# First raw-Bass version of the whole graph layer: score pass, three-head attention pass, two GRU cells and layer norm

A Trainium2 kernel in raw Bass, reviewed for correctness before it was run.

## The reference

~~~python
import numpy as np
import jax
import jax.numpy as jnp
def _softmax(x, axis=-1):
    return jax.nn.softmax(x, axis=axis)
def _gelu(x):
    return jax.nn.gelu(x, approximate=True)
def _silu(x):
    return jax.nn.silu(x)
def _sigmoid(x):
    return jax.nn.sigmoid(x)
def _layernorm(x, axis=-1, eps=1e-05):
    m = jnp.mean(x, axis=axis, keepdims=True)
    v = jnp.var(x, axis=axis, keepdims=True)
    return (x - m) / jnp.sqrt(v + eps)
def _scatter_add(tgt, idx, src, axis=0):
    return tgt.at[idx].add(src)
def _segment_sum(src, seg, n):
    return jax.ops.segment_sum(src, seg, n)
kernel_name = 'mk_adj_resnorm_d1_adj_r2_7f86a3'
def setup_inputs(seed: int=0):
    np.random.seed(seed)
    _w = jnp.asarray
    def _rec_inputs():
        import jax
        import jax.numpy as jnp
        _gk = jax.random.key(seed)
        x = -0.000929 + 1 * jax.random.normal(jax.random.fold_in(_gk, 1), (4096, 128), jnp.float32)
        _a = jax.random.bernoulli(jax.random.fold_in(_gk, 2), 0.000976562, (4096, 4096))
        _a = jnp.logical_or(_a, jnp.eye(4096, dtype=bool))
        _af = _a.astype(jnp.float32)
        _af = _af * jax.random.uniform(jax.random.fold_in(_gk, 3), (4096, 4096), jnp.float32, 0.05, 1)
        adj = _af
        return (x, adj)
    x, adj = _rec_inputs()
    def _L0_gnn_setup():
        import jax, jax.numpy as jnp
        import numpy as np
        N, H, HEADS = (2048, 128, 3)
        ALPHA = 0.2
        NEG_INF = -9000000000000000.0
        def _sign_adj(key, n, density):
            k1, k2 = jax.random.split(key)
            mask = jax.random.uniform(k1, (n, n)) < density
            sign = jnp.where(jax.random.uniform(k2, (n, n)) < 0.5, -1.0, 1.0)
            adj = jnp.where(mask, sign, 0.0).astype(jnp.float32)
            idx = jnp.arange(n)
            return adj.at[idx, idx].set(1.0)
        def _gru_cell(x, hstate, Wih, Whh, bih, bhh):
            gi = x @ Wih.T + bih
            gh = hstate @ Whh.T + bhh
            ir, iz, inn = jnp.split(gi, 3, axis=1)
            hr, hz, hn = jnp.split(gh, 3, axis=1)
            r = jax.nn.sigmoid(ir + hr)
            z = jax.nn.sigmoid(iz + hz)
            n = jnp.tanh(inn + r * hn)
            return (1.0 - z) * n + z * hstate
        def _gat_head(h, node_adj, edge_adj, W, a):
            hW = h @ W
            hp = (node_adj > 0).astype(hW.dtype) @ hW
            hm = (node_adj < 0).astype(hW.dtype) @ hW
            e_plus = jax.nn.leaky_relu(jnp.concatenate([hp, hm], axis=1) @ a, ALPHA)[:, 0]
            e_minus = jax.nn.leaky_relu(jnp.concatenate([hm, hp], axis=1) @ a, ALPHA)[:, 0]
            att = jnp.where(edge_adj > 0, e_plus[None, :], NEG_INF)
            att = jnp.where(edge_adj < 0, e_minus[None, :], att)
            att = jax.nn.softmax(att, axis=1)
            return att * edge_adj @ hW
        key = jax.random.key(seed)
        ks = jax.random.split(key, 16)
        std = 0.01
        gain = 1.414
        return {'h': jax.random.normal(ks[0], (N, H), jnp.float32), 'node_adj': _sign_adj(ks[1], N, 0.005), 'edge_adj': _sign_adj(ks[2], N, 0.005), 'gat_W': jax.random.normal(ks[3], (HEADS, H, H), jnp.float32) * (gain / np.sqrt(H, dtype=np.float32)), 'gat_a': jax.random.normal(ks[4], (HEADS, 2 * H, 1), jnp.float32) * 0.1, 'edge_Wih': jax.random.normal(ks[5], (3 * H, H), jnp.float32) * std, 'edge_Whh': jax.random.normal(ks[6], (3 * H, H), jnp.float32) * std, 'edge_bih': jnp.zeros((3 * H,), jnp.float32), 'edge_bhh': jnp.zeros((3 * H,), jnp.float32), 'node_Wih': jax.random.normal(ks[7], (3 * H, H), jnp.float32) * std, 'node_Whh': jax.random.normal(ks[8], (3 * H, H), jnp.float32) * std, 'node_bih': jnp.zeros((3 * H,), jnp.float32), 'node_bhh': jnp.zeros((3 * H,), jnp.float32)}
    _L0_gnn_all = _L0_gnn_setup()
    _L0_gnn_in = {k: v for k, v in _L0_gnn_all.items() if k in ('gat_W', 'gat_a', 'edge_Wih', 'edge_Whh', 'edge_bih', 'edge_bhh', 'node_Wih', 'node_Whh', 'node_bih', 'node_bhh')}
    del _L0_gnn_all
    return {'x': x, 'adj': adj, 'L0_gnn_gat_W': _L0_gnn_in['gat_W'], 'L0_gnn_gat_a': _L0_gnn_in['gat_a'], 'L0_gnn_edge_Wih': _L0_gnn_in['edge_Wih'], 'L0_gnn_edge_Whh': _L0_gnn_in['edge_Whh'], 'L0_gnn_edge_bih': _L0_gnn_in['edge_bih'], 'L0_gnn_edge_bhh': _L0_gnn_in['edge_bhh'], 'L0_gnn_node_Wih': _L0_gnn_in['node_Wih'], 'L0_gnn_node_Whh': _L0_gnn_in['node_Whh'], 'L0_gnn_node_bih': _L0_gnn_in['node_bih'], 'L0_gnn_node_bhh': _L0_gnn_in['node_bhh']}
def reference(x, adj, L0_gnn_gat_W, L0_gnn_gat_a, L0_gnn_edge_Wih, L0_gnn_edge_Whh, L0_gnn_edge_bih, L0_gnn_edge_bhh, L0_gnn_node_Wih, L0_gnn_node_Whh, L0_gnn_node_bih, L0_gnn_node_bhh):
    import jax
    import jax.numpy as jnp
    def _L0_gnn_ref(h, node_adj, edge_adj, gat_W, gat_a, edge_Wih, edge_Whh, edge_bih, edge_bhh, node_Wih, node_Whh, node_bih, node_bhh):
        import jax, jax.numpy as jnp
        import numpy as np
        N, H, HEADS = (2048, 128, 3)
        ALPHA = 0.2
        NEG_INF = -9000000000000000.0
        def _sign_adj(key, n, density):
            k1, k2 = jax.random.split(key)
            mask = jax.random.uniform(k1, (n, n)) < density
            sign = jnp.where(jax.random.uniform(k2, (n, n)) < 0.5, -1.0, 1.0)
            adj = jnp.where(mask, sign, 0.0).astype(jnp.float32)
            idx = jnp.arange(n)
            return adj.at[idx, idx].set(1.0)
        def _gru_cell(x, hstate, Wih, Whh, bih, bhh):
            gi = x @ Wih.T + bih
            gh = hstate @ Whh.T + bhh
            ir, iz, inn = jnp.split(gi, 3, axis=1)
            hr, hz, hn = jnp.split(gh, 3, axis=1)
            r = jax.nn.sigmoid(ir + hr)
            z = jax.nn.sigmoid(iz + hz)
            n = jnp.tanh(inn + r * hn)
            return (1.0 - z) * n + z * hstate
        def _gat_head(h, node_adj, edge_adj, W, a):
            hW = h @ W
            hp = (node_adj > 0).astype(hW.dtype) @ hW
            hm = (node_adj < 0).astype(hW.dtype) @ hW
            e_plus = jax.nn.leaky_relu(jnp.concatenate([hp, hm], axis=1) @ a, ALPHA)[:, 0]
            e_minus = jax.nn.leaky_relu(jnp.concatenate([hm, hp], axis=1) @ a, ALPHA)[:, 0]
            att = jnp.where(edge_adj > 0, e_plus[None, :], NEG_INF)
            att = jnp.where(edge_adj < 0, e_minus[None, :], att)
            att = jax.nn.softmax(att, axis=1)
            return att * edge_adj @ hW
        dn = jnp.diag(node_adj)
        de = jnp.diag(edge_adj)
        idx = jnp.arange(node_adj.shape[0])
        node_adj_norm = node_adj.at[idx, idx].add(-dn)
        edge_adj_norm = edge_adj.at[idx, idx].add(-de)
        node_support = node_adj_norm @ h
        edge_output = _gru_cell(node_support, h, edge_Wih, edge_Whh, edge_bih, edge_bhh)
        edge_support = _gat_head(h, node_adj_norm, edge_adj_norm, gat_W[0], gat_a[0])
        for i in range(1, HEADS):
            edge_support = edge_support + _gat_head(h, node_adj_norm, edge_adj_norm, gat_W[i], gat_a[i])
        edge_support = edge_support / HEADS
        node_output = _gru_cell(edge_support, h, node_Wih, node_Whh, node_bih, node_bhh)
        return de[:, None] * edge_output + dn[:, None] * node_output
    x = _layernorm(x + _L0_gnn_ref(x, adj, adj, L0_gnn_gat_W, L0_gnn_gat_a, L0_gnn_edge_Wih, L0_gnn_edge_Whh, L0_gnn_edge_bih, L0_gnn_edge_bhh, L0_gnn_node_Wih, L0_gnn_node_Whh, L0_gnn_node_bih, L0_gnn_node_bhh), axis=-1)
    return x
_drawn_inputs = setup_inputs
def setup_inputs(seed=0):
    import zlib
    import numpy as np
    out = dict(_drawn_inputs(seed))
    spreads = {'L0_gnn_edge_bih': (0.0, 0.402),
     'L0_gnn_edge_bhh': (0.0, 0.685),
     'L0_gnn_node_bih': (0.0, 0.434),
     'L0_gnn_node_bhh': (0.0, 0.667)}
    factors = {'L0_gnn_gat_W': 6.808,
     'L0_gnn_gat_a': 8.0,
     'L0_gnn_edge_Whh': 4.176,
     'L0_gnn_node_Wih': 6.795,
     'L0_gnn_node_Whh': 4.154}
    for name, (base, spread) in spreads.items():
        noise = np.random.default_rng([zlib.crc32(name.encode()), seed]).standard_normal(out[name].shape)
        drawn = base * np.exp(spread * noise) if base else spread * noise
        out[name] = jnp.asarray(drawn.astype(out[name].dtype))
    for name, factor in factors.items():
        out[name] = (out[name] * factor).astype(out[name].dtype)
    return out
~~~

## The kernel

A first version; none has passed the check yet.

The kernel computes the signed-graph attention layer, both GRU cells, the residual and the layer norm for 4096 nodes on one core, with hand-written semaphores and per-engine loops. A first pass over transposed adjacency blocks gives the node support and six leaky-ReLU scores per node, which go to DRAM and return as broadcast rows. A second pass builds each head's masked softmax over full rows, transposes the weights on the tensor engine and aggregates x before the head weight is applied. A last pass evaluates both GRU cells from one two-bank PSUM accumulation, with sigmoid written through tanh, and normalises all rows at the end.

~~~python
import numpy as np
from contextlib import ExitStack
import concourse.bass as bass
import concourse.mybir as mybir
P = 128
N = 4096
T = N // P
HEADS = 3
G3 = 3 * P
ALPHA = 0.2
NEG_INF = -9.0e15
EPS = 1e-5
fp32 = mybir.dt.float32
ALU = mybir.AluOpType
ACT = mybir.ActivationFunctionType
AX = mybir.AxisListType
def build(nc, d, out):
    ctx = ExitStack()
    with ctx:
        def sb(name, shape, dt=fp32):
            return ctx.enter_context(nc.sbuf_tensor(name, shape, dt))
        def pb(name, shape, dt=fp32):
            return ctx.enter_context(nc.psum_tensor(name, shape, dt))
        def sem(name):
            return ctx.enter_context(nc.semaphore(name))
        e_dram = nc.dram_tensor("e_rows", (2 * HEADS, N), fp32, kind="Internal").ap()
        X = sb("X", [P, T, P])
        XT = sb("XT", [P, N])
        ST = sb("ST", [P, N])
        NST = sb("NST", [P, N])
        E6 = sb("E6", [P, T, 2 * HEADS])
        diag = sb("diag", [P, T])
        W = sb("W", [P, HEADS, P])
        WT = sb("WT", [P, HEADS, P])
        a12 = sb("a12", [P, 2 * HEADS])
        U = sb("U", [P, 4 * HEADS])
        Wi = sb("Wi", [P, 2, G3])
        Wh = sb("Wh", [P, 2, G3])
        bias = sb("bias", [1, 2, 4 * P])
        braw = sb("braw", [1, 4, G3])
        ones = sb("ones", [P, P])
        ident = sb("ident", [P, P])
        off = sb("off", [P, P])
        eps = sb("eps", [P, 1])
        gA = sb("gA", [P, N])
        gB = sb("gB", [P, N])
        gC = sb("gC", [P, N])
        gEp = sb("gEp", [P, N])
        gEm = sb("gEm", [P, N])
        gW = sb("gW", [P, N])
        gH = sb("gH", [P, 2 * P])
        gN = sb("gN", [P, HEADS, P])
        gmx = sb("gmx", [P, 4])
        gH2 = sb("gH2", [P, 2 * HEADS])
        cur = sb("cur", [P, 3, P])
        th = sb("th", [P, 2, 2 * P])
        nn = sb("nn", [P, 2, P])
        gg = sb("gg", [P, 2, P])
        st6 = sb("st6", [P, 6])
        mv = sb("mv", [P, T, 2])
        mvc = sb("mvc", [P, 2])
        yc = sb("yc", [P, P])
        rstd = sb("rstd", [P, T])
        Y = sb("Y", [P, T, P])
        B = [pb(f"B{i}", [P, 4 * P]) for i in range(6)]
        GRU = pb("GRU", [P, 2, 4 * P])
        s_load = sem("s_load")
        s_c = sem("s_c")
        s_cb = sem("s_cb")
        s_u = sem("s_u")
        s_ue = sem("s_ue")
        block = ctx.enter_context(nc.Block())
        g = {k: sem("g_" + k) for k in (
            "at", "off", "off2", "pm", "mm", "ev", "e", "ed", "eg", "a", "aoff", "ep", "att", "mx",
            "ex", "w", "tr", "cp", "num", "nev", "sup", "sev", "chain")}
        f = {k: sem("f_" + k) for k in ("cur", "gates", "tanh", "pre", "n", "y", "chain", "sq", "rstd", "out", "norm")}
        LOADS = 16 * 11
        @block.sync
        def _(sp):
            with nc.allow_non_contiguous_dma(reason="small"):
                sp.dma_start(X[:, :, :], d["x"].rearrange("(t p) f -> p t f", p=P)).then_inc(s_load, 16)
                sp.dma_start(XT[:, :], d["xT"]).then_inc(s_load, 16)
                sp.dma_start(W[:, :, :], d["gatW"]).then_inc(s_load, 16)
                sp.dma_start(WT[:, :, :], d["gatWT"]).then_inc(s_load, 16)
                sp.dma_start(a12[:, :], d["a12"]).then_inc(s_load, 16)
                sp.dma_start(diag[:, :], d["diag"]).then_inc(s_load, 16)
                sp.dma_start(Wi[:, :, :], d["Wi"]).then_inc(s_load, 16)
                sp.dma_start(Wh[:, :, :], d["Wh"]).then_inc(s_load, 16)
                sp.dma_start(braw[0:1, :, :], d["b"]).then_inc(s_load, 16)
                sp.dma_start(ident[:, :], d["ident"]).then_inc(s_load, 16)
                sp.dma_start(off[:, :], d["off"]).then_inc(s_load, 16)
            adjT = d["adjT"].rearrange("(j p) i -> p j i", p=P)
            with sp.Fori(0, T) as t:
                sp.wait_ge(g["mm"], t)
                sp.dma_start(gA[:, :].rearrange("p (j i) -> p j i", i=P), adjT[:, :, bass.ds(t * P, P)]).then_inc(g["at"], 16)
            sp.wait_ge(g["ed"], T)
            with nc.allow_non_contiguous_dma(reason="the scores as rows"):
                for k in range(2 * HEADS):
                    sp.dma_start(e_dram[k, :].rearrange("(t p) -> p t", p=P), E6[:, :, k]).then_inc(g["eg"], 16)
            sp.wait_ge(g["eg"], 16 * 2 * HEADS)
            with sp.Fori(0, T) as t:
                sp.wait_ge(g["w"], t * HEADS)
                sp.dma_start(gA[:, :], d["adj"][bass.ds(t * P, P), :]).then_inc(g["a"], 16)
                for h in range(HEADS):
                    sp.wait_ge(g["att"], t * HEADS + h)
                    sp.dma_start(gEp[:, :], e_dram[h:h + 1, :].to_broadcast([P, N])).then_inc(g["ep"], 16)
                    sp.dma_start(gEm[:, :], e_dram[HEADS + h:HEADS + h + 1, :].to_broadcast([P, N])).then_inc(g["ep"], 16)
            sp.wait_ge(f["norm"], 1)
            sp.dma_start(out.rearrange("(t p) f -> p t f", p=P), Y[:, :, :]).then_inc(f["out"], 16)
            sp.wait_ge(f["out"], 16)
        @block.gpsimd
        def _(pool):
            nc.gpsimd.memset(ones[:, :], 1.0).then_inc(s_c, 1)
            nc.gpsimd.memset(eps[:, :], EPS).then_inc(s_c, 1)
        def final_pe(pe, i):
            pe.wait_ge(f["cur"], i + 1)
            pe.wait_ge(f["pre"], i)
            for k in range(2):
                ps = GRU[:, k, :]
                nc.tensor.matmul(ps, ones[0:1, :], bias[0:1, k, :], start=True, stop=False)
                nc.tensor.matmul(ps[:, 0:G3], cur[:, k, :], Wi[:, k, :], start=False, stop=False)
                nc.tensor.matmul(ps[:, 0:2 * P], cur[:, 2, :], Wh[:, k, 0:2 * P], start=False, stop=False)
                last = nc.tensor.matmul(ps[:, G3:], cur[:, 2, :], Wh[:, k, 2 * P:], start=False, stop=True)
            last.then_inc(f["gates"], 1)
        def final_act(act, i):
            act.wait_ge(f["gates"], i + 1)
            nc.scalar.activation(th[:, :, :], GRU[:, :, 0:2 * P], ACT.Tanh, scale=0.5).then_inc(f["tanh"], 1)
            act.wait_ge(f["pre"], i + 1)
            nc.scalar.activation(nn[:, :, :], gg[:, :, :], ACT.Tanh).then_inc(f["n"], 1)
        CH = 8
        def final_dve(dve, i):
            xt = X[:, bass.ds(i, 1), :]
            c = [0]
            def link(ins):
                ins.then_inc(f["chain"], 1)
                c[0] += 1
                dve.wait_ge(f["chain"], i * CH + c[0])
            dve.wait_ge(f["tanh"], i + 1)
            link(nc.vector.scalar_tensor_tensor(gg[:, :, :], th[:, :, 0:P], 1.0, GRU[:, :, G3:], ALU.add, ALU.mult))
            nc.vector.scalar_tensor_tensor(gg[:, :, :], gg[:, :, :], 0.5, GRU[:, :, 2 * P:G3], ALU.mult, ALU.add).then_inc(f["pre"], 1)
            dve.wait_ge(f["n"], i + 1)
            link(nc.vector.tensor_tensor(gg[:, :, :], xt.to_broadcast([P, 2, P]), nn[:, :, :], ALU.subtract))
            link(nc.vector.scalar_tensor_tensor(gg[:, :, :], th[:, :, P:], 1.0, gg[:, :, :], ALU.add, ALU.mult))
            link(nc.vector.scalar_tensor_tensor(gg[:, :, :], gg[:, :, :], 0.5, nn[:, :, :], ALU.mult, ALU.add))
            link(nc.vector.tensor_tensor(gg[:, 0, :], gg[:, 0, :], gg[:, 1, :], ALU.add))
            link(nc.vector.scalar_tensor_tensor(yc[:, :], gg[:, 0, :], diag[:, bass.ds(i, 1)],
                                                xt.rearrange("p a f -> p (a f)"), ALU.mult, ALU.add))
            link(nc.vector.bn_stats(st6[:, :], yc[:, :]))
            nc.vector.tensor_copy(Y[:, bass.ds(i, 1), :].rearrange("p a f -> p (a f)"), yc[:, :])
            link(nc.vector.bn_aggr(mvc[:, :], st6[:, :]))
            assert c[0] == CH
            nc.vector.tensor_copy(mv[:, bass.ds(i, 1), :].rearrange("p a f -> p (a f)"), mvc[:, :]).then_inc(f["y"], 1)
        @block.vector
        def _(dve):
            dve.wait_ge(s_load, LOADS)
            c = [0]
            for k in range(2):
                nc.vector.tensor_tensor(bias[0:1, k, 0:2 * P], braw[0:1, 2 * k, 0:2 * P], braw[0:1, 2 * k + 1, 0:2 * P], ALU.add)
                nc.vector.tensor_copy(bias[0:1, k, 2 * P:G3], braw[0:1, 2 * k, 2 * P:])
                last = nc.vector.tensor_copy(bias[0:1, k, G3:], braw[0:1, 2 * k + 1, 2 * P:])
            last.then_inc(s_cb, 1)
            dve.wait_ge(s_u, 1)
            for k, o in ((0, 0), (3, 3), (6, 3), (9, 0)):
                last = nc.vector.tensor_copy(U[:, k:k + 3], B[4][:, o:o + 3])
            last.then_inc(s_ue, 1)
            with dve.Fori(0, T) as t:
                dve.wait_ge(g["at"], 16 * (t + 1))
                blk = gA[:, bass.ds(t * P, P)]
                nc.vector.tensor_tensor(blk, blk, off[:, :], ALU.mult).then_inc(g["off"], 1)
                dve.wait_ge(g["off"], t + 1)
                nc.vector.tensor_scalar(gB[:, :], gA[:, :], 0.0, None, ALU.is_gt)
                nc.vector.tensor_scalar(gC[:, :], gA[:, :], 0.0, None, ALU.is_lt).then_inc(g["pm"], 1)
                dve.wait_ge(g["e"], t + 1)
                nc.vector.tensor_scalar(gH2[:, :], B[4][:, 0:6], ALPHA, None, ALU.mult).then_inc(g["off2"], 1)
                dve.wait_ge(g["off2"], t + 1)
                nc.vector.tensor_tensor(E6[:, bass.ds(t, 1), :].rearrange("p a f -> p (a f)"), B[4][:, 0:6], gH2[:, :], ALU.max).then_inc(g["ed"], 1)
            with dve.Fori(0, T) as t:
                dve.wait_ge(g["a"], 16 * (t + 1))
                blk = gA[:, bass.ds(t * P, P)]
                nc.vector.tensor_tensor(blk, blk, off[:, :], ALU.mult).then_inc(g["aoff"], 1)
                dve.wait_ge(g["aoff"], t + 1)
                for h in range(HEADS):
                    i = t * HEADS + h
                    c = [0]
                    def link(ins):
                        ins.then_inc(g["chain"], 1)
                        c[0] += 1
                        dve.wait_ge(g["chain"], i * 5 + c[0])
                    dve.wait_ge(g["ep"], 32 * (i + 1))
                    dve.wait_ge(g["tr"], 8 * i)
                    link(nc.vector.scalar_tensor_tensor(gB[:, :], gA[:, :], 0.0, gEp[:, :], ALU.is_gt, ALU.mult))
                    link(nc.vector.scalar_tensor_tensor(gC[:, :], gA[:, :], 0.0, gEm[:, :], ALU.is_lt, ALU.mult))
                    nc.vector.tensor_tensor(gB[:, :], gB[:, :], gC[:, :], ALU.add).then_inc(g["att"], 1)
                    dve.wait_ge(g["att"], i + 1)
                    link(nc.vector.tensor_scalar(gC[:, :], gA[:, :], 0.0, NEG_INF, ALU.is_equal, ALU.mult))
                    link(nc.vector.tensor_tensor(gB[:, :], gB[:, :], gC[:, :], ALU.add))
                    nc.vector.tensor_reduce(gmx[:, 1:2], gB[:, :], AX.X, ALU.max, negate=True).then_inc(g["mx"], 1)
                    dve.wait_ge(g["ex"], i + 1)
                    link(nc.vector.reciprocal(gmx[:, 3:4], gmx[:, 2:3]))
                    nc.vector.scalar_tensor_tensor(gB[:, :], gB[:, :], gmx[:, 3:4], gA[:, :], ALU.mult, ALU.mult).then_inc(g["w"], 1)
            with dve.Fori(0, T) as t:
                dve.wait_ge(f["gates"], t)
                dve.wait_ge(g["sev"], T)
                for k, src in enumerate((ST, NST, XT)):
                    last = nc.vector.tensor_copy(cur[:, k, :], src[:, bass.ds(t * P, P)])
                last.then_inc(f["cur"], 1)
                final_dve(dve, t)
            dve.wait_ge(f["sq"], 1)
            nc.vector.reciprocal(rstd[:, :], rstd[:, :]).then_inc(f["rstd"], 1)
            dve.wait_ge(f["rstd"], 1)
            for t in range(T):
                last = nc.vector.tensor_scalar(Y[:, t, :], Y[:, t, :], mv[:, t, 0:1], rstd[:, t:t + 1], ALU.subtract, ALU.mult)
            last.then_inc(f["norm"], 1)
        @block.scalar
        def _(act):
            with act.Fori(0, T) as t:
                act.wait_ge(g["mm"], t + 1)
                nc.scalar.activation(ST[:, bass.ds(t * P, P)], B[0][:, 0:P], ACT.Copy)
                nc.scalar.activation(gH[:, :], B[0][:, P:G3], ACT.Copy).then_inc(g["ev"], 1)
            with act.Fori(0, T) as t:
                for h in range(HEADS):
                    i = t * HEADS + h
                    act.wait_ge(g["mx"], i + 1)
                    nc.scalar.activation(gB[:, :], gB[:, :], ACT.Exp, bias=gmx[:, 1:2], accum_out=gmx[:, 2:3]).then_inc(g["ex"], 1)
                    for q in range(8):
                        act.wait_ge(g["tr"], 8 * i + q + 1)
                        nc.scalar.activation(gW[:, q * 512:(q + 1) * 512], B[q % 2][:, :], ACT.Copy).then_inc(g["cp"], 1)
                    act.wait_ge(g["num"], i + 1)
                    nc.scalar.activation(gN[:, h, :], B[2][:, 0:P], ACT.Copy).then_inc(g["nev"], 1)
                act.wait_ge(g["sup"], t + 1)
                nc.scalar.activation(NST[:, bass.ds(t * P, P)], B[3][:, 0:P], ACT.Copy, scale=1.0 / HEADS).then_inc(g["sev"], 1)
            with act.Fori(0, T) as t:
                final_act(act, t)
            act.wait_ge(f["y"], T)
            nc.scalar.activation(rstd[:, :], mv[:, :, 1], ACT.Sqrt, bias=eps[:, 0:1]).then_inc(f["sq"], 1)
        @block.tensor
        def _(pe):
            pe.wait_ge(s_load, LOADS)
            pe.wait_ge(s_c, 2)
            for h in range(HEADS):
                for k in range(2):
                    last = nc.tensor.matmul(B[4][:, 3 * k + h:3 * k + h + 1], WT[:, h, :], a12[:, 3 * k + h:3 * k + h + 1], start=True, stop=True)
            last.then_inc(s_u, 1)
            pe.wait_ge(s_ue, 1)
            pe.wait_ge(s_cb, 1)
            with pe.Fori(0, T) as t:
                pe.wait_ge(g["pm"], t + 1)
                pe.wait_ge(g["ev"], t)
                for k, src in enumerate((gA, gB, gC)):
                    for j in range(T):
                        last = nc.tensor.matmul(B[0][:, k * P:(k + 1) * P], X[:, j, :], src[:, j * P:(j + 1) * P], start=(j == 0), stop=(j == T - 1))
                last.then_inc(g["mm"], 1)
                pe.wait_ge(g["ev"], t + 1)
                pe.wait_ge(g["ed"], t)
                nc.tensor.matmul(B[4][:, 0:6], gH[:, 0:P], U[:, 0:6], start=True, stop=False)
                nc.tensor.matmul(B[4][:, 0:6], gH[:, P:], U[:, 6:12], start=False, stop=True).then_inc(g["e"], 1)
            with pe.Fori(0, T) as t:
                for h in range(HEADS):
                    i = t * HEADS + h
                    pe.wait_ge(g["w"], i + 1)
                    for q in range(8):
                        if q < 2:
                            pe.wait_ge(g["cp"], 8 * i)
                        else:
                            pe.wait_ge(g["cp"], 8 * i + q - 1)
                        for j in range(4):
                            last = nc.tensor.transpose(B[q % 2][:, j * P:(j + 1) * P], gB[:, (4 * q + j) * P:(4 * q + j + 1) * P], ident[:, :])
                        last.then_inc(g["tr"], 1)
                    pe.wait_ge(g["cp"], 8 * i + 8)
                    pe.wait_ge(g["nev"], i)
                    for j in range(T):
                        last = nc.tensor.matmul(B[2][:, 0:P], X[:, j, :], gW[:, j * P:(j + 1) * P], start=(j == 0), stop=(j == T - 1))
                    last.then_inc(g["num"], 1)
                pe.wait_ge(g["nev"], (t + 1) * HEADS)
                pe.wait_ge(g["sev"], t)
                for h in range(HEADS):
                    last = nc.tensor.matmul(B[3][:, 0:P], W[:, h, :], gN[:, h, :], start=(h == 0), stop=(h == HEADS - 1))
                last.then_inc(g["sup"], 1)
            with pe.Fori(0, T) as t:
                final_pe(pe, t)
def kernel(x, adj, L0_gnn_gat_W, L0_gnn_gat_a, L0_gnn_edge_Wih, L0_gnn_edge_Whh, L0_gnn_edge_bih, L0_gnn_edge_bhh,
           L0_gnn_node_Wih, L0_gnn_node_Whh, L0_gnn_node_bih, L0_gnn_node_bhh):
    import concourse.bacc as _bacc
    from concourse.bass_utils import run_bass_kernel_spmd as _run
    c = np.ascontiguousarray
    x, adj = np.asarray(x), np.asarray(adj)
    w, a = np.asarray(L0_gnn_gat_W), np.asarray(L0_gnn_gat_a)
    side = lambda e, n: c(np.stack([np.asarray(e).T, np.asarray(n).T], axis=1))
    arrays = {
        "x": c(x), "xT": c(x.T), "adj": c(adj), "adjT": c(adj.T),
        "diag": c(np.diagonal(adj).reshape(T, P).T),
        "gatW": c(w.transpose(1, 0, 2)), "gatWT": c(w.transpose(2, 0, 1)),
        "a12": c(a.reshape(HEADS, 2, P).transpose(2, 1, 0).reshape(P, 2 * HEADS)),
        "Wi": side(L0_gnn_edge_Wih, L0_gnn_node_Wih), "Wh": side(L0_gnn_edge_Whh, L0_gnn_node_Whh),
        "b": c(np.stack([np.asarray(v) for v in (L0_gnn_edge_bih, L0_gnn_edge_bhh, L0_gnn_node_bih, L0_gnn_node_bhh)])[None]),
        "ident": np.eye(P, dtype=np.float32), "off": 1 - np.eye(P, dtype=np.float32),
    }
    nc = _bacc.Bacc("TRN2", target_bir_lowering=False, num_devices=1)
    d = {k: nc.dram_tensor("in_" + k, v.shape, mybir.dt.from_np(v.dtype), kind="ExternalInput").ap() for k, v in arrays.items()}
    out = nc.dram_tensor("out", (N, P), fp32, kind="ExternalOutput").ap()
    build(nc, d, out)
    r = _run(nc, [{"in_" + k: v for k, v in arrays.items()}], core_ids=[0])
    return r.results[0]["out"]
~~~

## The check

The check is the build for the chip, then a run in the instruction-level simulator with its race detector on. The run must end, and the outputs must be finite and agree with the reference within bounds. The ways it can end:

A. it passes
B. a data race: two accesses to the same memory (SBUF, PSUM or DRAM) that nothing orders, a PSUM bank conflict among them
C. a semaphore race: a wait that different increments can meet, or an increment or clear that is not ordered with a wait and can change what the wait sees
D. deadlock or hang: instructions wait on each other for ever, whether the build finds the cycle, the simulator stops, or the run times out
E. NaN or inf turns up in an output or on the way
F. wrong values: finite, but they differ from the reference by more than the check allows
G. a read of memory that was never written or still holds another tile's data, or an access out of bounds
H. the build refuses the kernel: no space, an operand or instruction that the hardware rules do not allow, or a check of the builder such as low-precision accumulation
I. the chip stops the program with an error

## The review, before the run

**Space.** The eleven [128, 4096] fp32 buffers take 180,224 bytes per partition and the rest about 31,124, so about 211,350 in all. The Trainium skill's SBUF page leaves about 208 KiB (212,992), so it fits with roughly 1.5 KiB spare. PSUM is six single banks plus two for `GRU`, exactly eight.

**Pass 1.**
- `gA`: the load of trip t waits `g["mm"] >= t`. PE reaches `mm` only after `pm`, so DVE and PE have both finished reading.
- `gB`, `gC`: rewritten only after `at`, which follows PE's reads.
- `B[0]`: PE waits `g["ev"], t` before rewriting it.
- `gH`: ACT rewrites it after the next `mm`, which follows the score matmuls in PE order.
- `B[4]`: the U columns are guarded by `s_ue`, later trips by `g["ed"], t`. `gH2` is ordered through `e`.
- Three groups share bank `B[0]`, but each is finished before the next `start`, and clearing bits does not erase data.

**Scores through DRAM.** Six stores are followed by `wait_ge(g["eg"], 96)`, the full total, before any broadcast read. `ed >= T` also frees `gA` for pass 2.

**Pass 2, with i = 3t + h.**
- `gA` is reloaded after `w >= 3t`. Its only pass-2 readers are on DVE, ending with the instruction that increments `w`.
- `gEp`/`gEm` are reloaded after `att >= i`. DVE waits 32(i+1), both DMAs in full, and no later `ep` DMA can start before that.
- `gB` passes DVE → ACT (`mx`) → DVE (`ex`) → PE (`w`) → DVE (`tr >= 8i`). PE increments `tr` eight times per head, so 8i means every earlier transpose is done.
- `B[q % 2]`: chunk q needs chunk q−2 copied, which is cp = 8i+q−1, the value waited on. Chunks 0 and 1 wait for 8i.
- `gW` is overwritten only after ACT has waited `num`.
- `B[2]` is guarded by `nev >= i` and `B[3]` by `sev >= t`. `gN` is rewritten after the next `num`, which follows `sup` in PE order.
- `chain` receives five increments per head, matching `i * 5 + c[0]`. Every DVE result read by the next DVE instruction has a wait between.

**Pass 3.** `cur` is rewritten after `gates >= t`. `GRU` is rewritten after `pre >= i`, which follows ACT's tanh and both DVE reads. `th` is rewritten after `gates`, which needs the next `cur`, after the previous trip's last DVE read. `gg` and `nn` alternate under `pre` and `n`. There are eight links, equal to `CH`. `Y` and `mv` reach the final scaling through `y`, `sq` and `rstd`. `eps` reaches ACT transitively through PE's `s_c` wait.

**Deadlock.** Every wait names work from the same or an earlier trip whose producer can proceed. Sync's `att` wait for head h needs only head h−1, whose scores it has already issued.

**Layouts.** `B[4]` holds W·a1 and W·a2, and `U` orders them u1, u2, u2, u1, which gives e_plus and e_minus. `adjT` blocks give (adj·x)ᵀ, and `off` zeroes the diagonal in both passes. W is applied after aggregation, which is linear. The bias matmul fills all 512 columns, keeping the n-gate halves apart at 256 and 384. Both diagonals come from one `adj`, so one `diag` factor is right.

**Numerics.** A row without neighbours gives max −9e15, exp(0)=1, sum 4096, then multiplication by zero, as in the reference. Otherwise masked terms underflow to 0 and the sum is at least 1. Scores near 174 carry fp32 error around 1e-4, which is harmless.

**Least trusted.** The DVE pointer scalar `diag[:, bass.ds(i, 1)]` is addressed from a register, while `bn_stats` and `bn_aggr` get static tiles. After it come the thin SBUF margin and the `g` and `f` semaphores being entered after `nc.Block()`. No rule shown forbids any of these.

A 0.66, B 0.08, C 0.04, D 0.03, E 0.02, F 0.05, G 0.02, H 0.09, I 0.01

Forecast: A

## The result

The version passed the check.

## Why

Nothing earlier is shown and no run with a part removed, so the pass only says that the whole is ordered and accurate enough. The reasons below are read from the code, and every slip named is not run.

**`gB` in pass 2.** Three engines use one buffer, and each hand-over has its own semaphore. DVE finishes the scores and raises `mx`. ACT exponentiates in place and raises `ex`. DVE scales in place and raises `w`, and PE then transposes. The ring closes at `dve.wait_ge(g["tr"], 8 * i)`. PE raises `tr` once per chunk of four transposes and there are eight chunks, so 8i covers every transpose of all earlier heads. A wait one lower would let DVE write scores over the last chunk while PE reads it.

**The two transpose banks.** Chunk q reuses the bank of chunk q−2. PE waits for `8 * i + q - 1`, which is the value `cp` takes when chunk q−2 has been copied. With `q - 2` PE could write a bank that ACT is still reading, a bank conflict. For i = 0 the first two chunks wait for 0. There the last pass-1 trip's `pe.wait_ge(g["ev"], t + 1)` covers the ACT reads of `B[0]`.

**The broadcast rows.** Two DMAs share `ep`, and DVE waits for `32 * (i + 1)`, the full total. Sync issues the next pair only after DVE raises `att` for head i, which follows this wait, so later increments cannot make up that count. Waiting for 16 less could pass on partial completions of both.

**Same-engine dependencies on DVE.** On trn2 a DVE result read by the very next DVE instruction with no wait between can be read stale. The five links per head match `i * 5 + c[0]`, and the eight per final trip match `CH`. The unlinked copy of `yc` to `Y` reads a value already waited on, and the `bn_aggr` link follows it.

**GRU banks.** Each `k` fills one 2 KiB bank. Only the bias matmul has `start=True`, and it writes all 512 columns, so later partial-width matmuls add everywhere. A `start=True` on the `G3:` matmul would clear the bank's bits and drop the bias in those columns. The next trip's overwrite waits for `pre`, which follows ACT's tanh and both DVE reads.

**PSUM operands.** Leaky ReLU goes through `gH2`, so `tensor_tensor(..., B[4][:, 0:6], gH2[:, :], ALU.max)` has one PSUM input. Folding it into one instruction with `B[4]` twice would give two. The skill's PSUM page says the second is then read as zeros.

**Masking.** At non-zero entries the mask term is zero times −9e15, so the score is kept exactly. At zero entries the score is zero and −9e15 stands alone. Rows without neighbours get equal weights, and the multiplication by `gA` turns these to zero, as in the reference. Subtracting a large constant everywhere and adding it back would have wiped out the scores.

**Space.** 180,224 plus about 31,124 bytes fits in about 208 KiB. One more [128, 4096] fp32 buffer would not.

The evidence does not give the size of the numerical error, the remaining space as the builder counts it, or whether any wait is redundant.

## On a chip

The Trainium skill's page on ScalarE activation LUTs measures `Exp` off by up to 165 ULP. A simulator pass leaves open real overlap in time between DMAs and engines; nothing shown ran on a chip.

## The review in hindsight

The review forecast a pass and was right. What decided it was counting each shared buffer round its whole ring: "8i means every earlier transpose is done" for `gB`, "cp = 8i+q−1, the value waited on" for the banks, and "32(i+1), both DMAs in full" for the score rows. The three places it trusted least, the register-addressed `diag` scalar, the thin SBUF margin and the semaphores entered after `nc.Block()`, were all accepted by the check.

Two points were thin. "Scores near 174" is a typical spread for a row with about four neighbours, given without its derivation; the largest scores should be several times that, so their error may be larger than the estimate, though the pass shows it did not matter. The review also never stated that each DVE instruction takes at most one PSUM input, although `gH2` and `th` exist in SBUF in a way that keeps this true.

## What to carry to other kernels

In a hand-synchronised kernel, follow each reused buffer or bank once round to its next overwrite and compare the wait's number with the increments made per trip, including the first trip and the change from one loop to the next. Where several DMAs share a semaphore, a wait for the full total with no later DMA able to start before it is safe. Check also that every DVE result read by the next DVE instruction has a wait between, and that no DVE instruction takes two tensor inputs from PSUM.
